# A change to a kernel

A Trainium2 kernel in raw Bass. Each change is traced through the code before it is run; then its result is given, and at the end why.

## The inputs

From the reference program:

~~~python
kernel_name = 'mk_seq_preln_d1_jaxref_r4_d991a8'
_drawn_inputs = setup_inputs
def setup_inputs(seed: int=0):
    np.random.seed(seed)
    _w = jnp.asarray
    def _L0_attn_setup():
        import jax, jax.numpy as jnp
        import numpy as np
        D_MODEL = 256
        N_HEADS = 16
        D_K = D_MODEL // N_HEADS
        THETA = 10000.0
        def _rope(x, pos):
            half = D_K // 2
            inv_freq = THETA ** (-jnp.arange(0, half, dtype=jnp.float32) * 2.0 / D_K)
            ang = pos[:, None].astype(jnp.float32) * inv_freq[None, :]
            cos, sin = (jnp.cos(ang), jnp.sin(ang))
            x1, x2 = (x[..., 0::2], x[..., 1::2])
            r1 = x1 * cos - x2 * sin
            r2 = x1 * sin + x2 * cos
            out = jnp.stack([r1, r2], axis=-1).reshape(x.shape)
            return out
        key = jax.random.key(seed)
        ks = jax.random.split(key, 5)
        b, s = (4, 512)
        sc = 1.0 / np.sqrt(D_MODEL)
        return {'x': jax.random.normal(ks[0], (b, s, D_MODEL), dtype=jnp.float32), 'Wq': jax.random.normal(ks[1], (D_MODEL, D_MODEL), dtype=jnp.float32) * sc, 'Wk': jax.random.normal(ks[2], (D_MODEL, D_MODEL), dtype=jnp.float32) * sc, 'Wv': jax.random.normal(ks[3], (D_MODEL, D_MODEL), dtype=jnp.float32) * sc, 'Wo': jax.random.normal(ks[4], (D_MODEL, D_MODEL), dtype=jnp.float32) * sc}
    _L0_attn_in = _L0_attn_setup()
    def _L0_ffn_setup():
        import jax, jax.numpy as jnp
        import numpy as np
        INT8_MAX = 127.0
        def _absmax_scale(x, axes):
            amax = jnp.max(jnp.abs(x), axis=axes, keepdims=True)
            return jnp.maximum(amax, 1e-12) / INT8_MAX
        key = jax.random.key(seed)
        k1, k2 = jax.random.split(key)
        lhs = jax.random.normal(k1, (4, 2048, 256), dtype=jnp.float32)
        rhs = jax.random.normal(k2, (256, 256), dtype=jnp.float32)
        return {'lhs': lhs, 'rhs': rhs}
    _L0_ffn_in = _L0_ffn_setup()
    _d = {'L0_attn_x': _L0_attn_in['x'], 'L0_attn_Wq': _L0_attn_in['Wq'], 'L0_attn_Wk': _L0_attn_in['Wk'], 'L0_attn_Wv': _L0_attn_in['Wv'], 'L0_attn_Wo': _L0_attn_in['Wo'], 'L0_ffn_rhs': _L0_ffn_in['rhs']}
    _x0 = _d['L0_attn_x']
    _d['L0_attn_x'] = jax.random.normal(jax.random.fold_in(jax.random.key(seed), 1), (8, 1024, 256), dtype=_x0.dtype)
    del _x0
    return _d
def setup_inputs(seed=0):
    import zlib
    import numpy as np
    out = dict(_drawn_inputs(seed))
    spreads = {}
    factors = {}
    for name, (base, spread) in spreads.items():
        noise = np.random.default_rng([zlib.crc32(name.encode()), seed]).standard_normal(out[name].shape)
        drawn = base * np.exp(spread * noise) if base else spread * noise
        out[name] = jnp.asarray(drawn.astype(out[name].dtype))
    for name, factor in factors.items():
        out[name] = (out[name] * factor).astype(out[name].dtype)
    return out
~~~

## The kernel

This version passes the check below. Parts that the changes do not touch are left out, as marked.

~~~python
from contextlib import ExitStack
import numpy as np
import concourse.bass as bass
from concourse import mybir
F32 = mybir.dt.float32
BF16 = mybir.dt.bfloat16
ALU = mybir.AluOpType
ACT = mybir.ActivationFunctionType
AX = mybir.AxisListType
RMAX = bass.bass_isa.ReduceOp.max
P = 128
B, S, D = 8, 1024, 256
HEADS, DK = 16, 16
KH = D // P
SB = S // P
GH = 4
GROUPS = HEADS // GH
HH = P // DK
STACK = 6 * DK
BANK = 512
CHUNKS = S // BANK
EPS = 1e-5
MAGIC = 1.5 * 2.0 ** 23
NEG = -1e38
THETA = 10000.0
Q_PARTS = (0, 1, 2, 0, 1, 0)
K_PARTS = (0, 0, 0, 1, 1, 2)
COMBOS = [(c, kb) for c in range(CHUNKS) for kb in range(4 * (c + 1))]
NC = len(COMBOS)
STEPS = 2 * NC
def span(c, kb):
    q0 = max(BANK * c, P * kb)
    return q0, BANK * (c + 1) - q0, P * kb >= BANK * c
DIAGONAL = [n for n, (c, kb) in enumerate(COMBOS) if span(c, kb)[2]]
def max_fills():
    out = []
    for qb in range(SB):
        ranges = [(0, 0, P * (qb + 1))] if qb < 4 else [(0, 0, BANK), (1, BANK, P * (qb + 1) - BANK)]
        for part, k0, kw in ranges:
            per = min(GH, BANK // kw)
            per = {1: 1, 2: 2, 3: 2, 4: 4}[per] if kw != 3 * P else 1
            for h0 in range(0, GH, per):
                out.append((qb, part, h0, per, k0, kw, k0 + kw == P * (qb + 1)))
    return out
FILLS = max_fills()
NF = len(FILLS)
FILLS_AT = [5, 4, 3, 1, 5, 5, 5, 5, 5, 0, 0, 0]
assert sum(FILLS_AT) == NF == 38 and len(FILLS_AT) == NC
SIDE = {
    (0, 5): [("xt", 0)], (0, 6): [("xt", 1)], (0, 7): [("xt", 2)], (0, 8): [("xt", 3)],
    (0, 9): [("mx", 0), ("mx", 1)], (0, 10): [("qk", 0)],
    (1, 0): [("qk", 1)], (1, 1): [("qk", 2)], (1, 2): [("qk", 3), ("wo", 0)],
    (1, 4): [("tq", 0), ("wo", 1)], (1, 5): [("ff", 0)], (1, 6): [("tq", 1), ("wo", 2)],
    (1, 7): [("ff", 1)], (1, 8): [("tq", 2), ("wo", 3)], (1, 9): [("ff", 2), ("mx", 0), ("mx", 1)],
    (1, 10): [("tq", 3)], (1, 11): [("ff", 3)],
    (2, 0): [("qk", 4)], (2, 2): [("qk", 5)], (2, 4): [("qk", 6)], (2, 6): [("qk", 7)],
    (2, 9): [("mx", 0), ("mx", 1)],
    (3, 0): [("v", 0)], (3, 2): [("v", 1)], (3, 4): [("v", 2)], (3, 6): [("v", 3)],
    (3, 9): [("mx", 0), ("mx", 1)],
}
VECTOR_SIDE = {
    (0, 2): [("stats", 0)], (0, 3): [("stats", 1)], (0, 4): [("norm", 0), ("sums", 1)], (0, 5): [("norm", 1)],
    (0, 8): [("scale", 1)],
    (1, 3): [("quant", 0)], (1, 5): [("quant", 1)], (1, 7): [("quant", 2)], (1, 9): [("quant", 3)],
    (2, 4): [("sums", 0)], (2, 8): [("scale", 0)],
}
ROPE_OPS = 7
ROPE_HALF = 4 * ROPE_OPS
ROPE_AT = {1: [0, 2, 2, 1, 3, 4, 3, 3, 3, 3, 2, 2], 3: [2, 2, 2, 1, 3, 3, 3, 3, 3, 2, 2, 2]}
assert all(sum(v) == ROPE_HALF for v in ROPE_AT.values())
BY_SCALAR = ("xt", "qk", "v", "mx")
OF_NEXT, OF_LAST = ("xt", "qk", "v"), ("wo", "tq", "ff")
PROLOGUE = [("xt", n) for n in range(4)] + [("qk", n) for n in range(8)] + [("v", n) for n in range(4)]
class Body:
    def __init__(self, b, tail, ahead, used_before):
        self.b, self.tail, self.ahead, self.used_before = b, tail, ahead, used_before
    def side(self, g, ci):
        for kind, n in SIDE.get((g, ci), []):
            if kind in OF_NEXT and not self.ahead or kind in OF_LAST and not self.tail:
                continue
            if kind == "mx" and g == GROUPS - 1 and not self.ahead:
                continue
            yield kind, n
    def order(self):
        return [(g, kind, n) for g in range(GROUPS) for ci in range(NC) for kind, n in self.side(g, ci)]
    def use(self, g, kind, n):
        return self.used_before + self.order().index((g, kind, n))
    def emptied(self, kind, n):
        return self.used_before + [x[1:] for x in self.order()].index((kind, n)) + 1
PROLOGUE_USES = len(PROLOGUE) + 2
FIRST = Body(0, False, True, PROLOGUE_USES)
MID_USES = len(Body(1, True, True, 0).order())
LAST = Body(B - 1, True, False, PROLOGUE_USES + len(FIRST.order()) + (B - 2) * MID_USES)
END_USES = LAST.used_before + len(LAST.order())
def middle(b):
    return Body(b, True, True, PROLOGUE_USES + len(FIRST.order()) + (b - 1) * MID_USES)
def attention_quantised_kernel(nc, x, wqT, wkT, wvT, woT, rhs, cosT, sinT, out):
# ... lines 98 to 100 left out
    q_scratch = nc.dram_tensor("q_scratch", [B, 3, D, S], BF16, kind="Internal").ap()
    k_scratch = nc.dram_tensor("k_scratch", [B, 3, D, S], BF16, kind="Internal").ap()
    sum_scratch = nc.dram_tensor("sum_scratch", [B, HEADS, S], F32, kind="Internal").ap()
    rec_scratch = nc.dram_tensor("rec_scratch", [B, HEADS, S], F32, kind="Internal").ap()
    scratch = (q_scratch, k_scratch)
    with ExitStack() as ctx:
        def sb(name, shape, dt):
            return ctx.enter_context(nc.sbuf_tensor(name, shape, dt))
        def psum(name, shape, dt):
            return ctx.enter_context(nc.psum_tensor(name, shape, dt))
        def sem(name):
            return ctx.enter_context(nc.semaphore(name))
        wq, wk, wv, wo = (sb(f"w{c}", [P, KH, D], F32) for c in "qkvo")
# ... lines 114 to 123 left out
        minus_half = sb("minus_half", [P, SB], F32)
        xt = sb("xt", [P, SB, D], F32)
        xnT = sb("xnT", [P, KH, S], F32)
        stats = sb("stats", [P, SB, 6], F32)
        mean_var = sb("mean_var", [P, SB, 2], F32)
        var_eps = sb("var_eps", [P, SB], F32)
        rstd = sb("rstd", [P, SB], F32)
        raw = [sb(f"raw_{z}", [P, S], F32) for z in "qk"]
        swapped = [sb(f"swapped_{z}", [P, S], F32) for z in "qk"]
        rotated = sb("rotated", [P, BANK], F32)
        parts = [sb(f"parts_{z}", [P, 3, S], BF16) for z in "qk"]
        v_all = sb("v_all", [P, SB, D], F32)
        stack = [[sb(f"stack_{z}{g}", [P, GH, S], BF16) for g in range(GROUPS)] for z in "qk"]
        v_unit = [sb(f"v_unit{n}", [P, SB, GH, 2 * DK], F32) for n in range(2)]
        probs = [sb(f"probs{n}", [P, GH, BANK], F32) for n in range(2)]
        maxima = sb("maxima", [P, 2, SB, GH], F32)
        neg_max = sb("neg_max", [P, SB, GH], F32)
        neg_max_parts = sb("neg_max_parts", [P, SB, GH, 2], BF16)
        max_rows = sb("max_rows", [2 * GH, S], BF16)
        o_raw = [sb(f"o_raw{n}", [P, S], F32) for n in range(2)]
        attn = sb("attn", [P, KH, S], F32)
        sums = sb("sums", [HH * SB, P], F32)
        recips = sb("recips", [P, S], F32)
        res = sb("res", [P, SB, D], F32)
        stats2 = sb("stats2", [P, 2, 6], F32)
        mean_var2 = sb("mean_var2", [P, 2, 2], F32)
        var_eps2 = sb("var_eps2", [P, 2], F32)
        rstd2 = sb("rstd2", [P, 2], F32)
        xn2 = sb("xn2", [P, 2, D], F32)
# ... lines 153 to 157 left out
        ff_out = sb("ff_out", [P, 2, D], F32)
        scores = [psum(f"scores{n}", [P, 2, BANK], F32) for n in range(2)]
        max_bank = [psum(f"max_bank{n}", [P, BANK], F32) for n in range(2)]
        o_bank = psum("o_bank", [P, BANK], F32)
# ... lines 162 to 165 left out
        consts_f = sem("consts_f")
        consts_ready = sem("consts_ready")
        presets_ready = sem("presets_ready")
# ... lines 169 to 179 left out
        stack_loaded = [sem(f"stack_loaded{g}") for g in range(GROUPS)]
# ... lines 181 to 202 left out
        def positive(value):
            return not isinstance(value, int) or value > 0
        block = ctx.enter_context(nc.Block())
        @block.sync
        def _(sp):
            def load_x(n):
                sp.dma_start(xt[:, :, :], x_v[n]).then_inc(x_loaded, 16)
            def swap_pairs(h, z, emptied):
                sp.wait_ge(side_free, emptied)
                for odd in range(2):
                    sp.dma_start(swapped[z][odd:P:2, :], raw[z][1 - odd:P:2, :]).then_inc(pairs_swapped[z], 16)
            def store_parts(n, h, z):
                sp.wait_ge(rope_step, ROPE_HALF * (2 * n + h) + 2 * ROPE_OPS * (z + 1))
                dst = scratch[z][n, :, P * h:P * (h + 1), :].rearrange("p r s -> r p s")
                sp.dma_start(dst, parts[z][:, :, :]).then_inc(parts_stored[z], 16)
            def load_stack(n, g):
                for z in range(2):
                    sp.wait_ge(parts_stored[z], 16 * (2 * n + g // 2 + 1))
                    sp.sem_inc(passed, 1)
                if positive(GROUPS * (n - 1) + g + 1):
                    sp.wait_ge(scores_ready, STEPS * (GROUPS * (n - 1) + g + 1))
                sp.sem_inc(passed, 1)
                for z, order in enumerate((Q_PARTS, K_PARTS)):
                    for j, part in enumerate(order):
                        rows = scratch[z][n, part, GH * DK * g:GH * DK * (g + 1), :]
                        sp.dma_start(stack[z][g][DK * j:DK * (j + 1), :, :],
                                     rows.rearrange("(i d) s -> d i s", d=DK)).then_inc(stack_loaded[g], 16)
            def move_out(b, g, body=None):
                sp.wait_ge(o_copied, 2 * (GROUPS * b + g + 1))
                sp.sem_inc(passed, 1)
                if body is not None:
                    sp.wait_ge(side_ready, body.use(1, "wo", 3) + 1)
                for i in range(GH):
                    row = DK * (GH * (g % 2) + i)
                    sp.dma_start(attn[row:row + DK, g // 2, :],
                                 o_raw[g % 2][32 * i:32 * i + DK, :]).then_inc(o_moved[g % 2], 16)
                sp.dma_start(sum_scratch[b, GH * g:GH * (g + 1), :],
                             o_raw[g % 2][DK:P:32, :]).then_inc(o_moved[g % 2], 16)
            def load_sums(b, h):
                for n in range(2):
                    sp.wait_ge(o_moved[n], 16 * (GH + 1) * (2 * b + h + 1))
                src = sum_scratch[b, HH * h:HH * (h + 1), :].rearrange("h (n s) -> (h n) s", s=P)
                sp.dma_start(sums[:, :], src).then_inc(sums_loaded, 16)
# ... lines 246 to 257 left out
            def load_residual(n):
                if positive(64 * n):
                    sp.wait_ge(out_stored, 64 * n)
                sp.dma_start(res[:, :, :], x_v[n]).then_inc(res_loaded, 16)
            def store_out(n, j):
                sp.wait_ge(out_ready, 4 * n + j + 1)
                sp.dma_start(out_v[n, :, 2 * j:2 * j + 2, :], res[:, 2 * j:2 * j + 2, :]).then_inc(out_stored, 16)
            def run(body):
                b = body.b
                if body.ahead:
                    load_x(b + 1)
                if body.tail:
                    move_out(b - 1, 3)
                    load_sums(b - 1, 1)
                    store_parts(b, 1, 0)
                    store_parts(b, 1, 1)
                    load_stack(b, 2)
                    spread_recips(b - 1, 1)
                    load_residual(b - 1)
                    load_stack(b, 3)
                if body.ahead:
                    swap_pairs(0, 0, body.emptied("qk", 1))
                    swap_pairs(0, 1, body.emptied("qk", 3))
                if body.tail:
                    for j in range(3):
                        store_out(b - 1, j)
                move_out(b, 0, body if body.tail else None)
                if body.tail:
                    store_out(b - 1, 3)
                if body.ahead:
                    store_parts(b + 1, 0, 0)
                move_out(b, 1)
                if body.ahead:
                    store_parts(b + 1, 0, 1)
                load_sums(b, 0)
                if body.ahead:
                    load_stack(b + 1, 0)
                spread_recips(b, 0)
                if body.ahead:
                    load_stack(b + 1, 1)
                    swap_pairs(1, 0, body.emptied("qk", 5))
                    swap_pairs(1, 1, body.emptied("qk", 7))
                move_out(b, 2)
            load_x(0)
            for w, src in ((wq, wqT), (wk, wkT), (wv, wvT), (wo, woT), (rhs_f, rhs)):
                sp.dma_start(w[:, :, :], halves(src)).then_inc(weights_loaded, 16)
            for t, src in ((cos_t, cosT), (sin_t, sinT)):
                sp.dma_start(t[:, :], src).then_inc(tables_loaded, 16)
            for h in range(2):
                for z in range(2):
                    swap_pairs(h, z, PROLOGUE.index(("qk", 4 * h + 2 * z + 1)) + 1)
                for z in range(2):
                    store_parts(0, h, z)
                load_stack(0, 2 * h)
                load_stack(0, 2 * h + 1)
            run(FIRST)
            with sp.Fori(1, B - 1) as b:
                run(middle(b))
# ... lines 316 to 327 left out
            sp.wait_ge(recips_stored, 32 * B)
        @block.tensor
        def _(pe):
            def score_pair(b, g, ci, pair):
                u = GROUPS * b + g
                step = STEPS * u + 2 * ci + pair
                if ci == 0 and pair == 0:
                    pe.wait_ge(max_rows_placed, 16 * GH * (u + 1))
                if positive(step - 1):
                    pe.wait_ge(exp_done, step - 1)
                q0, w, _ = span(*COMBOS[ci])
                kb = COMBOS[ci][1]
                for j in range(2):
                    i = 2 * pair + j
                    last = nc.tensor.matmul(scores[pair][:, j, 0:w], stack[1][g][0:STACK + 2, i, P * kb:P * (kb + 1)],
                                            stack[0][g][0:STACK + 2, i, q0:q0 + w], start=True, stop=True)
                last.then_inc(scores_ready, 1)
            def values(b, g, ci):
                u = GROUPS * b + g
                c, kb = COMBOS[ci]
                q0, w, diagonal = span(c, kb)
                if ci == 0:
                    pe.wait_ge(v_unit_ready, u + 1)
                if kb == 0:
                    if positive(2 * u + c):
                        pe.wait_ge(o_copied, 2 * u + c)
                pe.wait_ge(exp_done, STEPS * u + 2 * ci + 2)
                if diagonal:
                    pe.wait_ge(diagonal_masked, len(DIAGONAL) * u + DIAGONAL.index(ci) + 1)
                for i in range(GH):
                    last = nc.tensor.matmul(o_bank[32 * i:32 * (i + 1), q0 - BANK * c:q0 - BANK * c + w],
                                            v_unit[g % 2][:, kb, i, :], probs[ci % 2][:, i, 0:w],
                                            start=(kb == 0), stop=(kb == 4 * c + 3), skip_group_check=True)
                last.then_inc(values_added, 1)
            def max_scores(b, g, f):
                qb, _, h0, heads, k0, kw, diagonal = FILLS[f]
                n = NF * (GROUPS * b + g) + f
                if f == 0:
                    pe.wait_ge(stack_loaded[g], 16 * 12 * (b + 1))
                if positive(n - 1):
                    pe.wait_ge(max_taken, n - 1)
                bank = max_bank[f % 2][:, 0:heads * kw].rearrange("p (h k) -> p h k", h=heads)
                if diagonal:
                    nc.tensor.matmul(bank[:, :, kw - P:kw], ident_b[:, :], mask[:, 0:heads, :],
                                     start=True, stop=False, skip_group_check=True)
                for i in range(heads):
                    last = nc.tensor.matmul(bank[:, i, :], stack[0][g][0:STACK, h0 + i, P * qb:P * (qb + 1)],
                                            stack[1][g][0:STACK, h0 + i, k0:k0 + kw],
                                            start=not diagonal and i == 0, stop=True, skip_group_check=True)
                last.then_inc(max_scores_ready, 1)
            def side(kind, n, use):
                if positive(use):
                    pe.wait_ge(side_free, use)
                half = side_bank[:, :].rearrange("p (s n) -> p s n", s=2)
                if kind == "xt":
                    for s in range(2):
                        for k in range(KH):
                            last = nc.tensor.transpose(side_bank[:, P * (2 * k + s):P * (2 * k + s + 1)],
                                                       xt[:, 2 * n + s, P * k:P * (k + 1)], ident_f[:, :])
                elif kind == "qk":
                    h, z, c = n // 4, n // 2 % 2, n % 2
                    for k in range(KH):
                        last = nc.tensor.matmul(side_bank[:, :], (wq, wk)[z][:, k, P * h:P * (h + 1)],
                                                xnT[:, k, BANK * c:BANK * (c + 1)], start=(k == 0), stop=(k == KH - 1))
                elif kind == "v":
                    for s in range(2):
                        for k in range(KH):
                            last = nc.tensor.matmul(half[:, s, :], xnT[:, k, P * (2 * n + s):P * (2 * n + s + 1)],
                                                    wv[:, k, :], start=(k == 0), stop=(k == KH - 1))
                elif kind == "mx":
                    for t in range(4):
                        lhs = neg_max_parts[:, 4 * n + t, :, :].rearrange("p h a -> p (h a)")
                        last = nc.tensor.matmul(side_bank[0:2 * GH, P * t:P * (t + 1)], lhs, ident_b[:, :],
                                                start=True, stop=True)
                elif kind == "wo":
                    for s in range(2):
                        for k in range(KH):
                            last = nc.tensor.matmul(half[:, s, :], attn[:, k, P * (2 * n + s):P * (2 * n + s + 1)],
                                                    wo[:, k, :], start=(k == 0), stop=(k == KH - 1))
                elif kind == "tq":
                    for s in range(2):
                        for k in range(KH):
                            last = nc.tensor.transpose(side_b16[:, s, k, :], quant_8[:, s, P * k:P * (k + 1)],
                                                       ident_b[:, :])
                else:
                    for s in range(2):
                        for k in range(KH):
                            last = nc.tensor.matmul(half[:, s, :], quantT[:, s, k, :], rhs_8[:, k, :],
                                                    start=(k == 0), stop=(k == KH - 1))
                last.then_inc(side_ready, 1)
            def side_wait(kind, n, element, unit):
                if kind == "xt":
                    pe.wait_ge(xn_ready, SB * element + 2 * n + 2)
                elif kind == "mx":
                    pe.wait_ge(neg_max_step, 3 * unit + 3)
                elif kind == "wo":
                    pe.wait_ge(attn_scaled, 2 * (element + 1))
                elif kind == "tq":
                    pe.wait_ge(tail_step, 13 * (4 * element + n + 1))
            def run(body):
                b = body.b
                for g in range(GROUPS):
                    for ci in range(NC):
                        if ci + 1 < NC:
                            nxt = (b, g, ci + 1)
                        elif g + 1 < GROUPS:
                            nxt = (b, g + 1, 0)
                        else:
                            nxt = (b + 1, 0, 0) if body.ahead else None
                        if nxt is not None:
                            score_pair(*nxt, 0)
                            score_pair(*nxt, 1)
                        if g + 1 < GROUPS or body.ahead:
                            bn, gn = (b, g + 1) if g + 1 < GROUPS else (b + 1, 0)
                            for f in range(sum(FILLS_AT[:ci]), sum(FILLS_AT[:ci + 1])):
                                max_scores(bn, gn, f)
                        for kind, n in body.side(g, ci):
                            element = b + 1 if kind in OF_NEXT else b - 1
                            side_wait(kind, n, element, GROUPS * b + g + 1)
                            side(kind, n, body.use(g, kind, n))
                        values(b, g, ci)
            pe.wait_ge(consts_ready, 1)
            pe.wait_ge(weights_loaded, 16 * 5)
            for use, (kind, n) in enumerate(PROLOGUE):
                side_wait(kind, n, 0, 0)
                side(kind, n, use)
            for f in range(NF):
                max_scores(0, 0, f)
            for n in range(2):
                side_wait("mx", n, 0, 0)
                side("mx", n, len(PROLOGUE) + n)
            score_pair(0, 0, 0, 0)
            score_pair(0, 0, 0, 1)
            run(FIRST)
            with pe.Fori(1, B - 1) as b:
                run(middle(b))
            run(LAST)
            for n in range(4):
# ... lines 466 to 469 left out
        def _(act):
            def exps(b, g, ci):
                u = GROUPS * b + g
                _, w, _ = span(*COMBOS[ci])
                for pair in range(2):
                    act.wait_ge(scores_ready, STEPS * u + 2 * ci + pair + 1)
                    if pair == 0:
                        if positive(NC * u + ci - 1):
# ... lines 478 to 480 left out
            def copy_o(b, g, c):
                u = GROUPS * b + g
                if positive(NC * u + (NC if c else 4)):
                    act.wait_ge(values_added, NC * u + (NC if c else 4))
                if c == 0:
                    if positive(16 * (GH + 1) * (2 * b + g // 2)):
# ... lines 487 to 519 left out
            def run(body):
                b = body.b
                for g in range(GROUPS):
                    for ci in range(NC):
                        exps(b, g, ci)
                        if ci == 0 and g > 0:
                            copy_o(b, g - 1, 1)
                        elif ci == 0 and body.tail:
                            copy_o(b - 1, GROUPS - 1, 1)
                        if ci == 4:
                            copy_o(b, g, 0)
                        if ci > 0:
                            for kind, n in body.side(g, ci - 1):
                                if kind in BY_SCALAR:
                                    place_group[0] = (g + 1) % GROUPS
                                    empty(kind, n, body.use(g, kind, n), b + 1, GROUPS * b + g + 1)
# ... lines 536 to 545 left out
        def _(dve):
            def take_max(b, g, f):
                qb, part, h0, heads, _, kw, _ = FILLS[f]
                n = NF * (GROUPS * b + g) + f
                if f == 0:
                    if positive(3 * (GROUPS * b + g)):
                        dve.wait_ge(neg_max_step, 3 * (GROUPS * b + g))
                dve.wait_ge(max_scores_ready, n + 1)
                bank = max_bank[f % 2][:, 0:heads * kw].rearrange("p (h k) -> p h k", h=heads)
                nc.vector.tensor_reduce(maxima[:, part, qb, h0:h0 + heads], bank, AX.X, ALU.max)\
                    .then_inc(max_taken, 1)
            def negate_max(b, g, use_before):
                u = GROUPS * b + g
                dve.wait_ge(max_taken, NF * (u + 1))
                nc.vector.tensor_reduce(neg_max[:, :, :], maxima[:, :, :, :].rearrange("p a q h -> p q h a"),
                                        AX.X, ALU.max, negate=True).then_inc(neg_max_step, 1)
                dve.wait_ge(neg_max_step, 3 * u + 1)
                if positive(16 * GH * u):
                    dve.wait_ge(max_rows_placed, 16 * GH * u)
                nc.vector.tensor_copy(neg_max_parts[:, :, :, 0], neg_max[:, :, :]).then_inc(neg_max_step, 1)
                dve.wait_ge(neg_max_step, 3 * u + 2)
                nc.vector.tensor_tensor(neg_max_parts[:, :, :, 1], neg_max[:, :, :], neg_max_parts[:, :, :, 0],
                                        ALU.subtract).then_inc(neg_max_step, 1)
            def statistics(n, k):
                if k == 0:
                    dve.wait_ge(x_loaded, 16 * (n + 1))
                    if positive(17 * n):
                        dve.wait_ge(norm_step, 17 * n)
                    if positive(SB * n):
                        dve.wait_ge(xn_ready, SB * n)
                for s in range(4 * k, 4 * k + 4):
                    nc.vector.bn_stats(stats[:, s, :], xt[:, s, :]).then_inc(norm_step, 1)
                if k == 1:
                    if positive(17 * n + SB):
                        dve.wait_ge(norm_step, 17 * n + SB)
                    dve.sem_inc(passed, 1)
                    for s in range(SB):
                        nc.vector.bn_aggr(mean_var[:, s, :], stats[:, s, :]).then_inc(norm_step, 1)
                    if positive(17 * n + 2 * SB):
                        dve.wait_ge(norm_step, 17 * n + 2 * SB)
                    nc.vector.tensor_scalar(var_eps[:, :], mean_var[:, :, 1], EPS, None, ALU.add)\
                        .then_inc(norm_step, 1)
            def normalise(n, k):
                dve.wait_ge(rstd_ready, n + 1)
                for s in range(4 * k, 4 * k + 4):
                    nc.vector.tensor_scalar(xt[:, s, :], xt[:, s, :], mean_var[:, s, 0:1], rstd[:, s:s + 1],
                                            ALU.subtract, ALU.mult).then_inc(xn_ready, 1)
            def invert_sums(b, h):
                dve.wait_ge(sums_loaded, 16 * (2 * b + h + 1))
                nc.vector.reciprocal(sums[:, :], sums[:, :]).then_inc(sums_inverted, 1)
            def scale_attn(b, h):
                dve.wait_ge(recips_loaded, 16 * HH * (2 * b + h + 1))
                for n in range(2):
                    dve.wait_ge(o_moved[n], 16 * (GH + 1) * (2 * b + h + 1))
                nc.vector.tensor_tensor(attn[:, h, :], attn[:, h, :], recips[:, :], ALU.mult).then_inc(attn_scaled, 1)
            half = side_bank[:, :].rearrange("p (s n) -> p s n", s=2)
            def add_attention(n, j, use):
# ... lines 603 to 617 left out
                dve.wait_ge(tail_step, t + 4)
                nc.vector.tensor_scalar(var_eps2[:, :], mean_var2[:, :, 1], EPS, None, ALU.add).then_inc(tail_step, 1)
            def quantise(n, j):
                t = 13 * (4 * n + j)
                dve.wait_ge(rstd2_ready, 4 * n + j + 1)
                for s in range(2):
                    nc.vector.tensor_scalar(xn2[:, s, :], res[:, 2 * j + s, :], mean_var2[:, s, 0:1],
                                            rstd2[:, s:s + 1], ALU.subtract, ALU.mult).then_inc(tail_step, 1)
                dve.wait_ge(tail_step, t + 7)
                nc.vector.tensor_reduce(row_amax[:, :], xn2[:, :, :], AX.X, ALU.max, apply_absolute_value=True)\
                    .then_inc(tail_step, 1)
                dve.wait_ge(tail_step, t + 8)
                nc.vector.tensor_scalar(row_scale[:, j, :], row_amax[:, :], 1e-12, 1.0 / 127.0, ALU.max, ALU.mult)\
                    .then_inc(tail_step, 1)
                dve.wait_ge(tail_step, t + 9)
                nc.vector.reciprocal(row_inv[:, :], row_scale[:, j, :]).then_inc(tail_step, 1)
                dve.wait_ge(tail_step, t + 10)
                for s in range(2):
                    nc.vector.tensor_scalar(xn2[:, s, :], xn2[:, s, :], row_inv[:, s:s + 1], MAGIC,
                                            ALU.mult, ALU.add).then_inc(tail_step, 1)
                dve.wait_ge(tail_step, t + 12)
                nc.vector.tensor_scalar(quant_8[:, :, :], xn2[:, :, :], MAGIC, 127.0, ALU.subtract, ALU.min)\
                    .then_inc(tail_step, 1)
            def copy_quantT(use):
                dve.wait_ge(side_ready, use + 1)
                nc.vector.tensor_scalar(quantT[:, :, :, :], side_b16, -127.0, None, ALU.max).then_inc(side_free, 1)
            def finish_rows(n, j, use):
                dve.wait_ge(side_ready, use + 1)
                if positive(4 * n + j):
                    dve.wait_ge(out_ready, 4 * n + j)
                for s in range(2):
                    last = nc.vector.scalar_tensor_tensor(out=ff_out[:, s, :], in0=half[:, s, :],
                                                          scalar=row_scale[:, j, s:s + 1], in1=rhs_scale[:, :],
                                                          op0=ALU.mult, op1=ALU.mult)
                last.then_inc(side_free, 1)
                dve.wait_ge(side_free, use + 1)
                rows = res[:, 2 * j:2 * j + 2, :]
                nc.vector.tensor_tensor(rows, rows, ff_out[:, :, :], ALU.add).then_inc(out_ready, 1)
            def run(body):
                b = body.b
                for g in range(GROUPS):
                    for ci in range(NC):
                        if g + 1 < GROUPS or body.ahead:
                            bn, gn = (b, g + 1) if g + 1 < GROUPS else (b + 1, 0)
                            for f in range(sum(FILLS_AT[:ci]), sum(FILLS_AT[:ci + 1])):
                                take_max(bn, gn, f)
                                if f == NF - 1:
                                    negate_max(bn, gn, 0)
                        for kind, n in body.side(g, ci):
                            use = body.use(g, kind, n)
                            if kind == "wo":
                                add_attention(b - 1, n, use)
                            elif kind == "tq":
                                copy_quantT(use)
                            elif kind == "ff":
                                finish_rows(b - 1, n, use)
                        for kind, n in VECTOR_SIDE.get((g, ci), []):
                            if kind == "stats" and body.ahead:
                                statistics(b + 1, n)
                            elif kind == "norm" and body.ahead:
                                normalise(b + 1, n)
                            elif kind == "sums" and (n == 0 or body.tail):
                                invert_sums(b - n, n)
                            elif kind == "scale" and (n == 0 or body.tail):
                                scale_attn(b - n, n)
                            elif kind == "quant" and body.tail:
                                quantise(b - 1, n)
            nc.vector.memset(maxima[:, 1, 0:4, :], NEG).then_inc(presets_ready, 1)
            statistics(0, 0)
            statistics(0, 1)
            dve.wait_ge(weights_loaded, 16 * 5)
            nc.vector.tensor_reduce(rhs_amax[:, :], rhs_f[:, :, :].rearrange("p k n -> p n k"), AX.X, ALU.max,
                                    apply_absolute_value=True).then_inc(rhs_step, 1)
            normalise(0, 0)
            normalise(0, 1)
            dve.wait_ge(rhs_reduced, 1)
            nc.vector.tensor_scalar(rhs_scale[:, :], rhs_inv[:, :], 1e-12, 1.0 / 127.0, ALU.max, ALU.mult)\
                .then_inc(rhs_step, 1)
            dve.wait_ge(rhs_step, 2)
            nc.vector.reciprocal(rhs_amax[:, :], rhs_scale[:, :]).then_inc(rhs_step, 1)
            dve.wait_ge(rhs_step, 3)
            for k in range(KH):
                nc.vector.tensor_tensor(rhs_f[:, k, :], rhs_f[:, k, :], rhs_amax[:, :], ALU.mult).then_inc(rhs_step, 1)
            dve.wait_ge(rhs_step, 5)
            nc.vector.tensor_scalar(rhs_f[:, :, :], rhs_f[:, :, :], MAGIC, MAGIC, ALU.add, ALU.subtract)\
                .then_inc(rhs_step, 1)
            dve.wait_ge(rhs_step, 6)
            nc.vector.tensor_scalar(rhs_8[:, :, :], rhs_f[:, :, :], 127.0, -127.0, ALU.min, ALU.max)\
                .then_inc(rhs_step, 1)
            dve.wait_ge(presets_ready, 1)
            for f in range(NF):
                take_max(0, 0, f)
            negate_max(0, 0, 0)
            run(FIRST)
            with dve.Fori(1, B - 1) as b:
                run(middle(b))
            run(LAST)
            invert_sums(B - 1, 1)
            scale_attn(B - 1, 1)
            for n in range(4):
                use = END_USES + 3 * n
                add_attention(B - 1, n, use)
                quantise(B - 1, n)
                copy_quantT(use + 1)
                finish_rows(B - 1, n, use + 2)
        @block.gpsimd
        def _(pool):
            def power(n):
                pool.wait_ge(norm_step, 17 * (n + 1))
                if positive(SB * n):
                    pool.wait_ge(xn_ready, SB * n)
                nc.gpsimd.tensor_tensor(rstd[:, :], var_eps[:, :], minus_half[:, :], ALU.pow).then_inc(rstd_ready, 1)
            def power2(n, j):
                pool.wait_ge(tail_step, 13 * (4 * n + j) + 5)
                nc.gpsimd.tensor_tensor(rstd2[:, :], var_eps2[:, :], minus_half[:, 0:2], ALU.pow)\
                    .then_inc(rstd2_ready, 1)
            def rope(n, h, k):
# ... lines 735 to 739 left out
                if op == 0:
                    pool.wait_ge(pairs_swapped[z], 32 * (2 * n + h + 1))
                    if k == 0:
                        pool.wait_ge(tables_loaded, 32)
                    args = (r, r, cos_t[:, cols], ALU.mult)
                elif op == 1:
                    args = (w, w, sin_t[:, cols], ALU.mult)
                elif op == 2:
                    pool.wait_ge(rope_step, t + 2)
                    args = (rotated[:, :], r, w, ALU.add)
                elif op == 3:
                    if positive(16 * (2 * n + h)):
                        pool.wait_ge(parts_stored[z], 16 * (2 * n + h))
                    args = (parts[z][:, 0, cols], r, w, ALU.add)
                elif op == 4:
                    pool.wait_ge(rope_step, t + 4)
                    args = (r, rotated[:, :], parts[z][:, 0, cols], ALU.subtract)
                elif op == 5:
                    args = (parts[z][:, 1, cols], rotated[:, :], parts[z][:, 0, cols], ALU.subtract)
                else:
                    pool.wait_ge(rope_step, t + 6)
                    args = (parts[z][:, 2, cols], r, parts[z][:, 1, cols], ALU.subtract)
                nc.gpsimd.tensor_tensor(*args).then_inc(rope_step, 1)
            def lay_out_values(b, g, emptied):
                u = GROUPS * b + g
                if emptied is not None:
                    pool.wait_ge(side_free, emptied)
                    pool.sem_inc(passed, 1)
                if positive(NC * (u - 1)):
                    pool.wait_ge(values_added, NC * (u - 1))
                pool.sem_inc(passed, 1)
                src = v_all[:, :, GH * DK * g:GH * DK * (g + 1)].rearrange("p k (h d) -> p k h d", d=DK)
                nc.gpsimd.tensor_copy(v_unit[g % 2][:, :, :, 0:DK], src).then_inc(v_unit_ready, 1)
            def mask_diagonal(b, g, ci):
                u = GROUPS * b + g
                pool.wait_ge(exp_done, STEPS * u + 2 * ci + 2)
                pool.sem_inc(passed, 1)
                block_ = probs[ci % 2][:, :, 0:P]
                nc.gpsimd.affine_select(out=block_, in_=block_, compare_op=ALU.is_ge, fill=zero, base=0,
                                        pattern=[[0, GH], [1, P]], channel_multiplier=-1)\
                    .then_inc(diagonal_masked, 1)
            def run(body):
                b = body.b
                for g in range(GROUPS):
                    k = 0
                    for ci in range(NC):
                        if ci in DIAGONAL:
                            mask_diagonal(b, g, ci)
                        if (g, ci) == (0, 3) and body.ahead:
                            power(b + 1)
                        if g < GROUPS - 1 and ci == 2:
                            lay_out_values(b, g + 1, None)
                        if g == GROUPS - 1 and ci == 8 and body.ahead:
                            lay_out_values(b + 1, 0, body.emptied("v", 3))
                        for kind, n in body.side(g, ci):
                            if kind == "wo":
                                power2(b - 1, n)
                        if g in ROPE_AT and body.ahead:
                            for _ in range(ROPE_AT[g][ci]):
                                rope(b + 1, g // 2, k)
                                k += 1
            nc.gpsimd.memset(ident_f[:, :], 0.0).then_inc(consts_f, 1)
            nc.gpsimd.memset(ident_b[:, :], 0.0).then_inc(consts_f, 1)
            nc.gpsimd.memset(mask[:, :, :], 0.0).then_inc(consts_f, 1)
            nc.gpsimd.memset(minus_half[:, :], -0.5).then_inc(consts_f, 1)
            for n in range(2):
                nc.gpsimd.memset(v_unit[n][:, :, :, :], 1.0).then_inc(consts_f, 1)
            pool.wait_ge(consts_f, 6)
            for g in range(GROUPS):
                nc.gpsimd.memset(stack[1][g][STACK:STACK + 2, :, :], 1.0).then_inc(consts_f, 1)
            pool.wait_ge(consts_f, 6 + GROUPS)
            zero = nc.gpsimd.to_reg(0.0)
            for m in (ident_f, ident_b):
                nc.gpsimd.affine_select(out=m[:, :], in_=m[:, :], compare_op=ALU.not_equal, fill=1.0, base=0,
                                        pattern=[[-1, P]], channel_multiplier=1).then_inc(consts_f, 1)
            nc.gpsimd.affine_select(out=mask[:, :, :], in_=mask[:, :, :], compare_op=ALU.is_ge, fill=NEG, base=0,
                                    pattern=[[0, GH], [-1, P]], channel_multiplier=1).then_inc(consts_f, 1)
            pool.wait_ge(consts_f, 9 + GROUPS)
            nc.gpsimd.sem_inc(consts_ready, 1)
            power(0)
            pool.wait_ge(rhs_step, 1)
            nc.gpsimd.partition_all_reduce(rhs_inv[:, :], rhs_amax[:, :], P, RMAX).then_inc(rhs_reduced, 1)
            for h in range(2):
                for k in range(ROPE_HALF):
                    rope(0, h, k)
                if h == 0:
                    lay_out_values(0, 0, len(PROLOGUE))
            run(FIRST)
            with pool.Fori(1, B - 1) as b:
                run(middle(b))
            run(LAST)
# ... lines 831 to 841 left out
def kernel(L0_attn_x, L0_attn_Wq, L0_attn_Wk, L0_attn_Wv, L0_attn_Wo, L0_ffn_rhs):
# ... lines 843 to 856 left out
    args = [nc.dram_tensor(name, a.shape, mybir.dt.from_np(a.dtype), kind="ExternalInput").ap()
            for name, a in arrays.items()]
    args.append(nc.dram_tensor("result", (B, S, D), F32, kind="ExternalOutput").ap())
# ... lines 860 to 863 left out
~~~

## The check

Each version is built for the chip and then run in the instruction-level simulator with its race detector on. The run must end, and the outputs must be finite and agree with the reference within bounds. A version can fail by a data race, a semaphore race, a deadlock, NaN or inf, wrong values, a read of memory that it has not written, or a refusal by the build. The simulator fills memory that was never written with NaN and refuses most reads of bytes that still belong to an earlier tile. The race detector takes semaphore waits and drains, with what follows from them, as order. Queue order serves between TensorE's matmuls and transposes, except in the row-tile case below; on another engine it does not order a compute instruction's write after an earlier compute instruction's read, whatever the distance. It also counts as data races, when nothing orders them, two engines on one PSUM bank and 32-partition quadrant, reads included; two matmuls from different row tiles of one tiling mode into one bank and quadrant; and two Pool instructions in which different Q7 cores both read or both write the same 16 partitions, the cores being counted from each operand's start partition. A wait on an engine's compute instruction covers its earlier compute instructions. Most reads of SBUF or PSUM bytes last written under another tensor's name are refused, padding included.

## Change 1, to the kernel above

~~~diff
--- before.py
+++ after.py
@@ -44,24 +44,32 @@
     return out
 FILLS = max_fills()
 NF = len(FILLS)
-FILLS_AT = [5, 4, 3, 1, 5, 5, 5, 5, 5, 0, 0, 0]
+FILLS_AT = [4, 3, 2, 1, 4, 4, 5, 4, 4, 3, 2, 2]
+AHEAD = 8
+EARLY = sum(FILLS_AT[AHEAD:])
 assert sum(FILLS_AT) == NF == 38 and len(FILLS_AT) == NC
+def fills_at(g, ci):
+    if ci >= AHEAD:
+        first = sum(FILLS_AT[AHEAD:ci])
+        return g + 2, range(first, first + FILLS_AT[ci])
+    first = EARLY + sum(FILLS_AT[:ci])
+    return g + 1, range(first, first + FILLS_AT[ci])
 SIDE = {
-    (0, 5): [("xt", 0)], (0, 6): [("xt", 1)], (0, 7): [("xt", 2)], (0, 8): [("xt", 3)],
-    (0, 9): [("mx", 0), ("mx", 1)], (0, 10): [("qk", 0)],
-    (1, 0): [("qk", 1)], (1, 1): [("qk", 2)], (1, 2): [("qk", 3), ("wo", 0)],
+    (0, 5): [("xt", 0)], (0, 6): [("xt", 1)], (0, 7): [("xt", 2)], (0, 8): [("mx", 0), ("mx", 1)],
+    (0, 9): [("xt", 3)], (0, 10): [("qk", 0)],
+    (1, 0): [("qk", 1)], (1, 1): [("qk", 2)], (1, 2): [("wo", 0)], (1, 3): [("qk", 3)],
     (1, 4): [("tq", 0), ("wo", 1)], (1, 5): [("ff", 0)], (1, 6): [("tq", 1), ("wo", 2)],
-    (1, 7): [("ff", 1)], (1, 8): [("tq", 2), ("wo", 3)], (1, 9): [("ff", 2), ("mx", 0), ("mx", 1)],
-    (1, 10): [("tq", 3)], (1, 11): [("ff", 3)],
-    (2, 0): [("qk", 4)], (2, 2): [("qk", 5)], (2, 4): [("qk", 6)], (2, 6): [("qk", 7)],
-    (2, 9): [("mx", 0), ("mx", 1)],
+    (1, 7): [("ff", 1)], (1, 8): [("mx", 0), ("mx", 1), ("tq", 2)], (1, 9): [("ff", 2), ("wo", 3)],
+    (1, 11): [("tq", 3)],
+    (2, 0): [("ff", 3)], (2, 1): [("qk", 4)], (2, 4): [("qk", 5)], (2, 5): [("qk", 6)], (2, 6): [("qk", 7)],
+    (2, 8): [("mx", 0), ("mx", 1)],
     (3, 0): [("v", 0)], (3, 2): [("v", 1)], (3, 4): [("v", 2)], (3, 6): [("v", 3)],
-    (3, 9): [("mx", 0), ("mx", 1)],
+    (3, 8): [("mx", 0), ("mx", 1)],
 }
 VECTOR_SIDE = {
     (0, 2): [("stats", 0)], (0, 3): [("stats", 1)], (0, 4): [("norm", 0), ("sums", 1)], (0, 5): [("norm", 1)],
     (0, 8): [("scale", 1)],
-    (1, 3): [("quant", 0)], (1, 5): [("quant", 1)], (1, 7): [("quant", 2)], (1, 9): [("quant", 3)],
+    (1, 3): [("quant", 0)], (1, 5): [("quant", 1)], (1, 7): [("quant", 2)], (1, 10): [("quant", 3)],
     (2, 4): [("sums", 0)], (2, 8): [("scale", 0)],
 }
 ROPE_OPS = 7
@@ -140,6 +148,7 @@
         neg_max = sb("neg_max", [P, SB, GH], F32)
         neg_max_parts = sb("neg_max_parts", [P, SB, GH, 2], BF16)
         max_rows = sb("max_rows", [2 * GH, S], BF16)
+        no_max = sb("no_max", [2, S], BF16)
         o_raw = [sb(f"o_raw{n}", [P, S], F32) for n in range(2)]
         attn = sb("attn", [P, KH, S], F32)
         sums = sb("sums", [HH * SB, P], F32)
@@ -227,6 +236,8 @@
                         rows = scratch[z][n, part, GH * DK * g:GH * DK * (g + 1), :]
                         sp.dma_start(stack[z][g][DK * j:DK * (j + 1), :, :],
                                      rows.rearrange("(i d) s -> d i s", d=DK)).then_inc(stack_loaded[g], 16)
+                for i in range(GH):
+                    sp.dma_start(stack[0][g][STACK:STACK + 2, i, :], no_max[:, :]).then_inc(stack_loaded[g], 16)
             def move_out(b, g, body=None):
                 sp.wait_ge(o_copied, 2 * (GROUPS * b + g + 1))
                 sp.sem_inc(passed, 1)
@@ -303,6 +314,7 @@
                 sp.dma_start(w[:, :, :], halves(src)).then_inc(weights_loaded, 16)
             for t, src in ((cos_t, cosT), (sin_t, sinT)):
                 sp.dma_start(t[:, :], src).then_inc(tables_loaded, 16)
+            sp.wait_ge(presets_ready, 2 + GROUPS)
             for h in range(2):
                 for z in range(2):
                     swap_pairs(h, z, PROLOGUE.index(("qk", 4 * h + 2 * z + 1)) + 1)
@@ -339,8 +351,8 @@
                 kb = COMBOS[ci][1]
                 for j in range(2):
                     i = 2 * pair + j
-                    last = nc.tensor.matmul(scores[pair][:, j, 0:w], stack[1][g][0:STACK + 2, i, P * kb:P * (kb + 1)],
-                                            stack[0][g][0:STACK + 2, i, q0:q0 + w], start=True, stop=True)
+                    last = nc.tensor.matmul(scores[pair][:, j, 0:w], stack[1][g][:, i, P * kb:P * (kb + 1)],
+                                            stack[0][g][:, i, q0:q0 + w], start=True, stop=True)
                 last.then_inc(scores_ready, 1)
             def values(b, g, ci):
                 u = GROUPS * b + g
@@ -363,7 +375,7 @@
                 qb, _, h0, heads, k0, kw, diagonal = FILLS[f]
                 n = NF * (GROUPS * b + g) + f
                 if f == 0:
-                    pe.wait_ge(stack_loaded[g], 16 * 12 * (b + 1))
+                    pe.wait_ge(stack_loaded[g], 16 * 16 * (b + 1))
                 if positive(n - 1):
                     pe.wait_ge(max_taken, n - 1)
                 bank = max_bank[f % 2][:, 0:heads * kw].rearrange("p (h k) -> p h k", h=heads)
@@ -371,8 +383,8 @@
                     nc.tensor.matmul(bank[:, :, kw - P:kw], ident_b[:, :], mask[:, 0:heads, :],
                                      start=True, stop=False, skip_group_check=True)
                 for i in range(heads):
-                    last = nc.tensor.matmul(bank[:, i, :], stack[0][g][0:STACK, h0 + i, P * qb:P * (qb + 1)],
-                                            stack[1][g][0:STACK, h0 + i, k0:k0 + kw],
+                    last = nc.tensor.matmul(bank[:, i, :], stack[0][g][:, h0 + i, P * qb:P * (qb + 1)],
+                                            stack[1][g][:, h0 + i, k0:k0 + kw],
                                             start=not diagonal and i == 0, stop=True, skip_group_check=True)
                 last.then_inc(max_scores_ready, 1)
             def side(kind, n, use):
@@ -434,18 +446,26 @@
                             nxt = (b, g + 1, 0)
                         else:
                             nxt = (b + 1, 0, 0) if body.ahead else None
+                        gf, fills = fills_at(g, ci)
+                        fills = list(fills) if gf < GROUPS or body.ahead else []
+                        bf, gf = (b, gf) if gf < GROUPS else (b + 1, gf - GROUPS)
                         if nxt is not None:
                             score_pair(*nxt, 0)
+                        for f in fills[0:1]:
+                            max_scores(bf, gf, f)
+                        if nxt is not None:
                             score_pair(*nxt, 1)
-                        if g + 1 < GROUPS or body.ahead:
-                            bn, gn = (b, g + 1) if g + 1 < GROUPS else (b + 1, 0)
-                            for f in range(sum(FILLS_AT[:ci]), sum(FILLS_AT[:ci + 1])):
-                                max_scores(bn, gn, f)
+                        for f in fills[1:2]:
+                            max_scores(bf, gf, f)
                         for kind, n in body.side(g, ci):
                             element = b + 1 if kind in OF_NEXT else b - 1
                             side_wait(kind, n, element, GROUPS * b + g + 1)
                             side(kind, n, body.use(g, kind, n))
+                        for f in fills[2:3]:
+                            max_scores(bf, gf, f)
                         values(b, g, ci)
+                        for f in fills[3:]:
+                            max_scores(bf, gf, f)
             pe.wait_ge(consts_ready, 1)
             pe.wait_ge(weights_loaded, 16 * 5)
             for use, (kind, n) in enumerate(PROLOGUE):
@@ -453,6 +473,8 @@
                 side(kind, n, use)
             for f in range(NF):
                 max_scores(0, 0, f)
+            for f in range(EARLY):
+                max_scores(0, 1, f)
             for n in range(2):
                 side_wait("mx", n, 0, 0)
                 side("mx", n, len(PROLOGUE) + n)
@@ -554,7 +576,7 @@
                 bank = max_bank[f % 2][:, 0:heads * kw].rearrange("p (h k) -> p h k", h=heads)
                 nc.vector.tensor_reduce(maxima[:, part, qb, h0:h0 + heads], bank, AX.X, ALU.max)\
                     .then_inc(max_taken, 1)
-            def negate_max(b, g, use_before):
+            def negate_max(b, g):
                 u = GROUPS * b + g
                 dve.wait_ge(max_taken, NF * (u + 1))
                 nc.vector.tensor_reduce(neg_max[:, :, :], maxima[:, :, :, :].rearrange("p a q h -> p q h a"),
@@ -657,12 +679,13 @@
                 b = body.b
                 for g in range(GROUPS):
                     for ci in range(NC):
-                        if g + 1 < GROUPS or body.ahead:
-                            bn, gn = (b, g + 1) if g + 1 < GROUPS else (b + 1, 0)
-                            for f in range(sum(FILLS_AT[:ci]), sum(FILLS_AT[:ci + 1])):
-                                take_max(bn, gn, f)
+                        gf, fills = fills_at(g, ci)
+                        if gf < GROUPS or body.ahead:
+                            bf, gf = (b, gf) if gf < GROUPS else (b + 1, gf - GROUPS)
+                            for f in fills:
+                                take_max(bf, gf, f)
                                 if f == NF - 1:
-                                    negate_max(bn, gn, 0)
+                                    negate_max(bf, gf)
                         for kind, n in body.side(g, ci):
                             use = body.use(g, kind, n)
                             if kind == "wo":
@@ -683,6 +706,9 @@
                             elif kind == "quant" and body.tail:
                                 quantise(b - 1, n)
             nc.vector.memset(maxima[:, 1, 0:4, :], NEG).then_inc(presets_ready, 1)
+            nc.vector.memset(no_max[:, :], 0.0).then_inc(presets_ready, 1)
+            for g in range(GROUPS):
+                nc.vector.memset(stack[0][g][STACK:P, :, :], 0.0).then_inc(presets_ready, 1)
             statistics(0, 0)
             statistics(0, 1)
             dve.wait_ge(weights_loaded, 16 * 5)
@@ -704,10 +730,12 @@
             dve.wait_ge(rhs_step, 6)
             nc.vector.tensor_scalar(rhs_8[:, :, :], rhs_f[:, :, :], 127.0, -127.0, ALU.min, ALU.max)\
                 .then_inc(rhs_step, 1)
-            dve.wait_ge(presets_ready, 1)
+            dve.wait_ge(presets_ready, 2 + GROUPS)
             for f in range(NF):
                 take_max(0, 0, f)
-            negate_max(0, 0, 0)
+            negate_max(0, 0)
+            for f in range(EARLY):
+                take_max(0, 1, f)
             run(FIRST)
             with dve.Fori(1, B - 1) as b:
                 run(middle(b))
@@ -806,15 +834,18 @@
                 nc.gpsimd.memset(v_unit[n][:, :, :, :], 1.0).then_inc(consts_f, 1)
             pool.wait_ge(consts_f, 6)
             for g in range(GROUPS):
+                nc.gpsimd.memset(stack[1][g][STACK:P, :, :], 0.0).then_inc(consts_f, 1)
+            pool.wait_ge(consts_f, 6 + GROUPS)
+            for g in range(GROUPS):
                 nc.gpsimd.memset(stack[1][g][STACK:STACK + 2, :, :], 1.0).then_inc(consts_f, 1)
-            pool.wait_ge(consts_f, 6 + GROUPS)
+            pool.wait_ge(consts_f, 6 + 2 * GROUPS)
             zero = nc.gpsimd.to_reg(0.0)
             for m in (ident_f, ident_b):
                 nc.gpsimd.affine_select(out=m[:, :], in_=m[:, :], compare_op=ALU.not_equal, fill=1.0, base=0,
                                         pattern=[[-1, P]], channel_multiplier=1).then_inc(consts_f, 1)
             nc.gpsimd.affine_select(out=mask[:, :, :], in_=mask[:, :, :], compare_op=ALU.is_ge, fill=NEG, base=0,
                                     pattern=[[0, GH], [-1, P]], channel_multiplier=1).then_inc(consts_f, 1)
-            pool.wait_ge(consts_f, 9 + GROUPS)
+            pool.wait_ge(consts_f, 9 + 2 * GROUPS)
             nc.gpsimd.sem_inc(consts_ready, 1)
             power(0)
             pool.wait_ge(rhs_step, 1)
~~~

### Trace

1. Hunks in order.
- `FILLS_AT` is redistributed. `AHEAD = 8` and `EARLY` are new, and `fills_at` gives unit g+2 from ci 8 on.
- `SIDE` and `VECTOR_SIDE` are rescheduled: mx moves to ci 8, and xt 3, qk 3, wo 3, tq 3, ff 3, qk 4 to 6 and quant 3 move.
- `no_max` [2, S] BF16 is a new SBUF tensor. `load_stack` adds four DMAs of it into `stack[0][g]` rows 96:98, on `stack_loaded[g]`.
- SP waits for `presets_ready` at 2 + GROUPS.
- The score and max matmuls contract over all 128 rows. The `stack_loaded` target goes from 16 * 12 to 16 * 16.
- PE `run` spreads fills between score pairs, sides and `values`. A prologue loop adds EARLY fills of unit 1.
- `negate_max` loses an argument. DVE `run` uses `fills_at`, and DVE adds five memsets.
- Pool adds four memsets, with `consts_f` targets raised.

2. Fill arithmetic. The last four entries of `FILLS_AT` are 4+3+2+2, so EARLY is 11. The first eight are 4+3+2+1+4+4+5+4 = 27, and 11 + 27 = 38. Unit u+1 gets f 11 to 37 in ci 0 to 7, then unit u+2 gets f 0 to 10 in ci 8 to 11. The index n therefore rises by one each time, and because 38 is even, f%2 still alternates banks. `take_max` at f 0 of unit u+2 waits for `neg_max_step` 3(u+2). `negate_max` of u+1 delivers that at ci 7, so `maxima` is not overwritten early.

3. Rows 96 to 127. Who writes them before PE reads them? In `stack[1]`, Pool zeroes 96:128, waits for `consts_f` 10, writes 1.0 to 96:98, waits for 14, and after three more increments waits for 17 = 9 + 8. PE waits for `consts_ready`. In `stack[0]`, DVE zeroes 96:128. The increments of `presets_ready` are 1+1+4 = 6, which is SP's target before any `load_stack`. PE reaches those bytes through `stack_loaded`, so the rows are written and ordered.

4. Do the max rows spoil the max fills? Rows 96:98 of `stack[0][g]` hold old maxima until `load_stack` overwrites them with `no_max`. That DMA comes after `scores_ready` of the previous element's unit, so the old readers are done. New maxima come only after mx, which waits for `neg_max_step` 3*unit+3, hence after all 38 fills of the unit. A fill sees 0 × 1 in those rows and adds nothing. Twelve plus four DMAs give 16 × 16 per element, matching the wait.

5. Is each stack loaded in time for the earlier fills? (0,8) needs `load_stack(b, 2)`, which SP issues after `move_out(b-1, 3)` and `store_parts(b, 1, 1)`; these depend on the previous body and on copy_o at (0,0). (1,8) needs group 3, after `spread_recips(b-1, 1)`, which follows DVE's sums at (0,4). (2,8) needs (b+1, 0), behind `store_out(b-1, 3)`, whose ff 3 is at (2,0). (3,8) needs (b+1, 1), behind sums 0 at (2,4). Nothing there waits on a later PE point. The bodies of `spread_recips`, `copy_o` and `empty` are partly left out.

6. Space. `no_max` takes 2048 bytes per partition. The printed tensors with plausible sizes for the left-out ones come to about 210,144 bytes. The Trainium skill's SBUF page gives 224 KiB less the 16 KiB descriptor carveout, 212,992 bytes. It appears to fit, though the left-out declarations prevent an exact total.

7. Rescheduled sides, data first. In DVE order: wo 0 (1,2), quant 0 (1,3), tq 0 (1,4), ff 0 (1,5). At the end: tq 2 (1,8), ff 2 and wo 3 (1,9), quant 3 (1,10), tq 3 (1,11), ff 3 (2,0). `quant_8` is rewritten only after DVE has copied the previous tq, and `quantT` only after the previous ff. The data order holds.

8. Sides against the fill interleaving. PE now issues, within one ci: fills[0:1], fills[1:2], every side of the ci, fills[2:3], `values`, fills[3:]. DVE still runs the whole `for f in fills: take_max(bf, gf, f)` loop first and only then `for kind, n in body.side(g, ci)`. Can a second side of a ci need DVE while DVE needs a third fill?

9. Run b = 1, g = 1, ci = 4, the first place with such a pair. `SIDE[(1, 4)]` is `[("tq", 0), ("wo", 1)]`; both pass the filter since `tail` is true. `FILLS_AT[4]` is 4, and first = 11 + (4+3+2+1) = 21, so the fills are 21, 22, 23, 24 of group 2 (gf = 2 < GROUPS).
- PE issues score pair 0, fill 21, score pair 1, fill 22.
- PE then does tq 0 at use U: `wait_ge(tail_step, 13 * ...)` is met by quant 0 at DVE (1,3), and `side_free` >= U is met by qk 3, which ACT empties at its (1,4). tq 0 is issued.
- Next is wo 1 at use U+1: `pe.wait_ge(side_free, use)` needs U+1, so tq 0 must be emptied.

10. Who empties tq 0? Only DVE's `copy_quantT`, with `.then_inc(side_free, 1)`, in DVE's side loop for (1,4). Before it DVE must run `take_max(1, 2, 23)`, which executes `dve.wait_ge(max_scores_ready, n + 1)` for fill 23. That increment comes from `max_scores(bf, gf, f)` in `for f in fills[2:3]`, which PE reaches only after wo 1. PE waits on DVE's `side_free`; DVE waits on PE's `max_scores_ready`. Both sit at waits in their own streams, and no other printed instruction could supply either count: ACT's `BY_SCALAR` lacks tq. The cycle is closed and independent of timing.

11. Does the old order explain why the passing version escapes? There all fills of a ci preceded its sides on PE, matching DVE's order. The new version breaks the match at ci with two sides, the first one DVE's, and three or more fills: (1,4), (1,6) with 5 fills, and (1,9) with ff 2, wo 3 and 3 fills.

12. Could something stop earlier? The FIRST body has `tail` false, so wo, tq and ff are absent. Its paired sides are mx 0, mx 1, emptied by ACT at ci 9 after exps; the scores of ci 9 are issued on PE before the sides of ci 8, so those proceed. In the prologue the EARLY fills of (0,1) meet `take_max(0, 1, f)` in the same order. Nothing printed fails there.

13. Weighing. The stack rows, counts, buffer reuse and load timing close. The cycle at b = 1, (1,4), is certain on every schedule and comes in the first trip of the loop over middle bodies. The forecast is a hang.

Verdict before the run: it deadlocks (chance of passing: 3 in 100).

### Result

The version deadlocked.

~~~text
DeadlockException: Deadlock detected!
simulate(): machine quiescent with 24 timeline(s) still parked — deadlock:
  Core 0: PE waits for ACT, ACT waits for PE.
  The program has branches, so an instruction said to be still to come may never run.
  Core 0: PE is stuck at I-2886 (Matmult, kernel.py:417): side_free (Sem112) is 53 and must be >= 54. ACT I-5685 (Activation, kernel.py:516) adds 1 on each pass of its loop, and ACT is stuck in that loop at I-5883; 65 more instructions would add to it.
  Core 0: ACT is stuck at I-5883 (RegisterAlu, just before kernel.py:501): scores_ready (Sem127) is 132 and must be >= 133. PE I-2219 (Matmult, kernel.py:354) adds
~~~

## Trying a fix

Steps 9 and 10 found it: PE's `side_free` 53 of 54 is wo 1 (use 54) awaiting tq 0, which DVE must empty. ACT's `scores_ready` 132 of 133 is ci 6 of the same unit, a consequence. The cut message omits DVE. Step 11's other pairs need the same cure.

~~~diff
--- before.py
+++ after.py
@@ -681,10 +681,8 @@
                     for ci in range(NC):
                         gf, fills = fills_at(g, ci)
-                        if gf < GROUPS or body.ahead:
-                            bf, gf = (b, gf) if gf < GROUPS else (b + 1, gf - GROUPS)
-                            for f in fills:
-                                take_max(bf, gf, f)
-                                if f == NF - 1:
-                                    negate_max(bf, gf)
+                        fills = list(fills) if gf < GROUPS or body.ahead else []
+                        bf, gf = (b, gf) if gf < GROUPS else (b + 1, gf - GROUPS)
+                        for f in fills[0:2]:
+                            take_max(bf, gf, f)
                         for kind, n in body.side(g, ci):
                             use = body.use(g, kind, n)
@@ -695,4 +693,8 @@
                             elif kind == "ff":
                                 finish_rows(b - 1, n, use)
+                        for f in fills[2:]:
+                            take_max(bf, gf, f)
+                            if f == NF - 1:
+                                negate_max(bf, gf)
                         for kind, n in VECTOR_SIDE.get((g, ci), []):
                             if kind == "stats" and body.ahead:
~~~

DVE now takes two fills, empties the sides, then takes the rest, matching PE's order, so tq 0 no longer waits for fill 23. This covers (1,4), (1,6) and (1,9). Fill 37 is the fourth at ci 7, so `negate_max` still precedes mx at ci 8. No count or space changes. The remaining risk is a race or wait in left-out lines that the deadlock hid; a pass is likely. Chance of passing: 82 in 100.

The patched version passed the check.

The run confirms that the reordered DVE loop ends the deadlock and that no other checked fault shows; nothing ran on a chip. The patch cures the fault: a slot's third and later `take_max` follow the side work, as PE issues them. It gives up no part of the change, only DVE's freedom to take those fills before its sides. The same loop mends (1,6) and (1,9), though no run tested either alone.

## Why change 1 failed

The rule is the code's own: two in-order streams must meet their mutual waits in compatible order. In the kernel before the change PE issued every fill of a ci before its sides, and DVE took them in that order, so no side of a ci stood in front of a fill of that same ci. A chip would hang too; the Trainium skill's page on debugging hangs lists unsatisfiable semaphore waits.

The trace in hindsight. Steps 8 to 10 decided it, and they hold. Step 10 names DVE where the message names ACT as adder; the `BY_SCALAR` filter and the count bear the trace out. Step 6's total rests on assumed sizes of left-out tensors, and step 5 partly on the left-out `spread_recips` and `copy_o`. The later pairs of step 11, at (1,6) and (1,9), were not reached by the failing run, since (1,4) stops first. The patched version keeps the `no_max` rows, the 16 * 16 count and the early fills and passes in the simulator, which settles those doubts there only.

To carry over. When one engine's work is interleaved more finely, such as max fills split around side-bank uses, replay the consumer's order in each slot. Where two uses share a single bank, check that the engine emptying the first does not wait beforehand for something the producer issues after the second.
